# A change to a kernel

A Trainium2 kernel in Tile. Each change is traced through the code before it is run; then its result is given, and at the end why.

## The inputs

From the reference program:

~~~python
kernel_name = 'mk_adj_preln_d4_adj_128_3893f7'
~~~

The reference program's inputs, by name, type and shape:

~~~text
x: float32 [2708, 128]
adj: float32 [2708, 2708]
L1_gnn_msg_w: float32 [128, 256]
L1_gnn_msg_b: float32 [128]
L1_gnn_upd_w: float32 [128, 256]
L1_gnn_upd_b: float32 [128]
L1_gnn_ln_w: float32 [128]
L1_gnn_ln_b: float32 [128]
L2_gnn_W_msg: float32 [128, 128]
L2_gnn_b_msg: float32 [128]
L2_gnn_W_ih: float32 [384, 128]
L2_gnn_W_hh: float32 [384, 128]
L2_gnn_b_ih: float32 [384]
L2_gnn_b_hh: float32 [384]
L3_gnn_ff0_w: float32 [2, 128, 128]
L3_gnn_ff1_w: float32 [2, 128, 128]
L3_gnn_attn_w: float32 [2, 256]
L3_gnn_g1: float32 [128]
L3_gnn_b1: float32 [128]
L3_gnn_g2: float32 [128]
L3_gnn_b2: float32 [128]
~~~

## The kernel

This version passes the check below. Parts that the changes do not touch are left out, as marked.

~~~python
from contextlib import ExitStack
import concourse.bass as bass
import concourse.tile as tile
from concourse import mybir
from concourse._compat import with_exitstack
from concourse.masks import make_identity
F32 = mybir.dt.float32
BF16 = mybir.dt.bfloat16
AF = mybir.ActivationFunctionType
ALU = mybir.AluOpType
AX = mybir.AxisListType
U16 = mybir.dt.uint16
# ... lines 13 to 15 left out
P = 128
N = 2708
D = 128
NT = (N + P - 1) // P
FULL = N // P
TAIL = N - FULL * P
CH = 512
# ... lines 23 to 31 left out
GROUPS = [(t, min(4, NT - t)) for t in range(0, NT, 4)]
LIMIT = 30.0
def size(t):
    return min(P, N - t * P)
# ... lines 36 to 38 left out
def listed_layers(ctx: ExitStack, tc: tile.TileContext, x, adj, w, out, flag):
    nc = tc.nc
    const = ctx.enter_context(tc.tile_pool(name="const", bufs=1))
    small = ctx.enter_context(tc.tile_pool(name="small", bufs=3))
# ... lines 43 to 45 left out
    def bank(name):
        return ps.tile([P, CH], F32, tag="ps", name=name)
    xs = const.tile([P, NT, D], F32, name="xs")
    h = const.tile([P, NT, D], F32, name="hs")
    adjT = dram.tile([P, NT, N], F32, name="adjT")
    nc.vector.memset(xs[:, NT - 1, :], 0.0)
    nc.sync.dma_start(xs[:, 0:4, :], x[0 : 4 * P, :].rearrange("(t p) d -> p t d", p=P))
    def load_rest():
        for t, k in ((4, 8), (12, FULL - 12)):
            nc.sync.dma_start(xs[:, t : t + k, :], x[t * P : (t + k) * P, :].rearrange("(t p) d -> p t d", p=P))
        nc.sync.dma_start(xs[0:TAIL, FULL, :], x[FULL * P : N, :])
    ident = const.tile([P, P], F32, name="ident")
    make_identity(nc, ident)
    waiting = []
    def load(pool, name):
        t = pool.tile(list(w[name].shape), F32, name=name)
        waiting.append((t, w[name], {}))
        return t
    def load_columns(pool, name):
        k = w[name].shape[0] // P
        t = pool.tile([P, k], F32, name=name)
        waiting.append((t, w[name].rearrange("(k p) -> p k", p=P), dict(allow_slow_non_contiguous=True)))
# ... lines 68 to 74 left out
    def moments(src, name, pool=small):
        k = len(src)
        st = pool.tile([P, k, 6], F32, name=name + "_st")
        mv = pool.tile([P, k, 2], F32, name=name + "_mv")
        r = pool.tile([P, 4, k], F32, name=name + "_r")
        for q in range(k):
            nc.vector.bn_stats(st[:, q, :], src[q])
            nc.vector.bn_aggr(mv[:, q, :], st[:, q, :])
        nc.vector.tensor_scalar(r[:, 3, :], mv[:, :, 1], EPS, None, ALU.add)
        nc.gpsimd.tensor_tensor(r[:, 0, :], r[:, 3, :], minus_half[:, 0:k], ALU.pow)
        return mv, r
    def factors(mv, r):
        rstd, shift, tmp, ve = (r[:, q, :] for q in range(4))
        nc.vector.tensor_tensor(tmp, rstd, rstd, ALU.mult)
        nc.vector.tensor_tensor(tmp, tmp, ve, ALU.mult)
        nc.vector.tensor_scalar(tmp, tmp, -0.5, 1.5, ALU.mult, ALU.add)
        nc.vector.tensor_tensor(rstd, rstd, tmp, ALU.mult)
        nc.vector.scalar_tensor_tensor(shift, mv[:, :, 0], -1.0, rstd, op0=ALU.mult, op1=ALU.mult)
        return rstd, shift
    def scale_rows(dst, src, rstd, shift, func):
        for q in range(len(src)):
            nc.scalar.activation(dst[q], src[q], func, bias=shift[:, q : q + 1], scale=rstd[:, q : q + 1])
    def tiles_of(v, t, k):
        return [v[:, t + q, :] for q in range(k)]
    def span(t, k):
        return t * P, min(k * P, N - t * P)
    def turn(dst, p, rows, k, first=0, copy=None):
        for q in range(k):
            m = size(first + q)
            nc.tensor.transpose(p[:, q * P : q * P + m], rows(q)[0:m, :], ident[0:m, 0:m])
        n = span(first, k)[1]
        (copy or nc.vector.tensor_copy)(dst, p[:, 0:n])
    late = ctx.enter_context(tc.tile_pool(name="late", bufs=1))
    lists = ExitStack()
    keep = lists.enter_context(tc.tile_pool(name="keep", bufs=1))
# ... lines 110 to 121 left out
    nc.gpsimd.iota(count, [[1, P]], base=0, channel_multiplier=0, allow_small_or_imprecise_dtypes=True)
# ... lines 123 to 125 left out
    nc.gpsimd.tensor_copy(ident_h, ident)
    part = keep.tile([P, 1], F32, name="part")
    nc.gpsimd.iota(part, [[0, 1]], base=0, channel_multiplier=1, allow_small_or_imprecise_dtypes=True)
    before = keep.tile([P, P], BF16, name="before")
# ... lines 130 to 162 left out
    def turn_rows(g):
        t, k = GROUPS[g]
        c, n = span(t, k)
        turn(hT[:, c : c + n], bank("p_h1"), lambda q: h[:, t + q, :], k, t, nc.scalar.copy)
    def blocks_of(g):
        return 4 * g, min(4, NB - 4 * g)
    def destinations(g):
        b0, bn = blocks_of(g)
        p = bank("p_d")
# ... lines 172 to 183 left out
    def take_lead(g, rest=None):
        state["r", g] = []
        for src, dst, q0, q1, k in state.pop(("d", g)):
            r = (d_rest if rest is None else rest)[0:k, q0:q1, :]
            nc.vector.tensor_tensor(r, src, dst[0], ALU.subtract)
            state["r", g].append((r, dst))
# ... lines 190 to 193 left out
    def sum_rows(g):
        t, k = GROUPS[g]
        for q in range(t, t + k):
            junk = pool.tile([P, D], F32, name="junk")
            nc.scalar.activation(junk, xs[:, q, :], AF.Copy, accum_out=flat[:, 0, q : q + 1])
# ... lines 199 to 202 left out
    def sum_squares(g):
        t, k = GROUPS[g]
        for q in range(t, t + k):
            junk = pool.tile([P, D], F32, name="junk")
            nc.scalar.activation(
                junk, xs[:, q, :], AF.Square, bias=flat[:, 0, q : q + 1], accum_out=flat[:, 1, q : q + 1]
# ... lines 209 to 219 left out
    def normal_rows(dst, g, rstd=None, shift=None):
        t, k = GROUPS[g]
        for q in range(k):
            r, b = (flat[:, 2, t : t + k], flat[:, 0, t : t + k]) if rstd is None else (rstd, shift)
            scale_rows([dst[:, t + q, 0:D]], [xs[:, t + q, :]], r[:, q : q + 1], b[:, q : q + 1], AF.Relu)
# ... lines 225 to 233 left out
    marked = l0.enter_context(tc.tile_pool(name="l0n", bufs=8))
    turned = l0.enter_context(tc.tile_pool(name="l0t", bufs=5))
# ... lines 236 to 240 left out
    last_sums = lastp.tile([D, P + TAIL], F32, name="sums5")
# ... lines 242 to 271 left out
    def list_cut(c, s, n):
# ... lines 273 to 275 left out
        for b in range(4 * c, min(4 * c + 4, NB)):
            if b == n:
                units.append((b, nears.pop(n)[0:m, 0:m]))
# ... lines 279 to 289 left out
    def work_cut(c, s, between=()):
        steps = iter(between)
        g0, gk = GROUPS[s]
        t0, tk = GROUPS[c]
# ... lines 294 to 296 left out
        if s == 0:
            accs[c] = sump.tile([P, CH], F32, name="sums")
        dgs = []
        if c == s:
            for q in range(gk):
                m = size(g0 + q)
                e = (g0 + q) * P - lo
                dgs.append(marked.tile([P, P], F32, name="dg", bufs=4))
                nc.gpsimd.tensor_tensor(dgs[q][0:m, 0:m], a[0:m, q, e : e + m], ident[0:m, 0:m], ALU.mult)
        def products(n):
            m, w = size(n), span(t0, tk)[1]
            nc.tensor.matmul(
                accs[c][:, 0:w], h0[0:m, n, :], a[0:m, n - g0, t0 * P - lo : t0 * P - lo + w],
# ... lines 310 to 312 left out
        js = list(range(t0, t0 + tk))
        held = []
        turns = [js[q : q + 2] for q in range(0, tk, 2)] if gk < 4 == tk else [[j] for j in js]
        for js in turns:
            p = turnp.tile([P, CH], F32, name="p_T")
            k, n = size(js[0]), len(js)
            for i, j in enumerate(js):
                for q in range(gk):
                    m, e = size(g0 + q), j * P - lo
                    nc.tensor.transpose(
                        p[0:k, i * iw + q * P : i * iw + q * P + m], a[0:m, q, e : e + k], ident[0:m, 0:m]
                    )
            if not held:
                aT = turned.tile([P, 2 * CH], F32, name="aT")
            for i, j in enumerate(js):
# ... lines 328 to 333 left out
            if k < P or size(js[-1] + 1) < P or (len(held) + n) * iw > 2 * CH or js[-1] == t0 + tk - 1:
                j, n = held[0], len(held)
                written.append((
# ... lines 337 to 339 left out
            for _ in range(2 if c == 0 else 1):
# ... lines 341 to 343 left out
        for _ in steps:
# ... lines 345 to 347 left out
        for q, dg in enumerate(dgs):
# ... lines 349 to 362 left out
    def turn_sums(g):
        t, k = GROUPS[g]
        p = sums_p[g] = bank("p_s0")
        for q in range(k):
            m = size(t + q)
            nc.tensor.transpose(p[0:m, q * P : (q + 1) * P], sums_T[g][:, q * P : q * P + m], ident)
    def sums_of(g, q):
        return sums_p[g][:, q * P : (q + 1) * P]
    def spread(g):
        t, k = GROUPS[g]
        part_x = pool.tile([P, 4, D], F32, bufs=1, name="part_x")
        for q in range(k):
            nc.scalar.activation(part_x[:, q, :], sums_of(g, q), AF.Identity, scale=inv[:, t + q : t + q + 1])
            if q == k - 1:
                nc.gpsimd.tensor_tensor(xs[:, t : t + k, :], xs[:, t : t + k, :], part_x[:, 0:k, :], ALU.add)
            yield
    def add(g):
        t, k = GROUPS[g]
        invert(g)
        for q in range(k):
            m = size(t + q)
            nc.vector.scalar_tensor_tensor(
                xs[0:m, t + q, :], sums_of(g, q)[0:m, :], inv[0:m, t + q : t + q + 1], xs[0:m, t + q, :],
                op0=ALU.mult, op1=ALU.add,
            )
    def measure(g):
        state["m", g] = moments(tiles_of(xs, *GROUPS[g]), "n4")
    def rows(g):
        t, k = GROUPS[g]
        scale_rows(tiles_of(h, t, k), tiles_of(xs, t, k), *factors(*state.pop(("m", g))), AF.Relu)
# ... lines 393 to 397 left out
    nc.vector.tensor_scalar(offdiag, ident, -1.0, 1.0, ALU.mult, ALU.add)
    state["m", -1] = moments(tiles_of(xs, 0, 4), "n4")
# ... lines 400 to 486 left out
    def select_rows(t):
        sel = (selpool if t % 4 else opener).tile([P, NB, E], BF16, name="sel")
        compare(sel, ends4, ALU.is_ge)
        state[t] = dict(sel=sel, ys=[])
# ... lines 491 to 499 left out
    def fetch(t, half):
# ... lines 501 to 503 left out
            st["line"] = own_tile(t, [P, HP], F32, "line")
        if t == 0:
            y = bank("y0")[:, 0 : HB * C].rearrange("p (b c) -> p b c", c=C)
# ... lines 507 to 516 left out
        st["ys"].append(y)
    def place(t):
        st = state[t]
        lead = st["lead"]
        slot = own_tile(t, [P, NB], F32, "slot")
# ... lines 522 to 530 left out
        for half, y in enumerate(st.pop("ys")):
# ... lines 532 to 566 left out
    def project(k):
        p = projected[k] = bank("p_s") if k else sump.tile([P, CH], F32, name="sums")
# ... lines 569 to 590 left out
    for i, (c, s) in enumerate(order):
        g0, gk = GROUPS[s]
        list_cut(c, s, g0)
        if i == 0:
            state["f", 0] = factors(*state.pop(("m", -1)))
            list_cut(c, s, g0 + 1)
            state["m", 1] = moments(tiles_of(xs, *GROUPS[1]), "n4")
            list_cut(c, s, g0 + 2)
            state["f", 1] = factors(*state.pop(("m", 1)))
# ... lines 600 to 637 left out
        if c == LAST - 1:
            if s == 1:
                ranked = rank(0, FIRST, bank("p_r"))
# ... lines 641 to 654 left out
            if s == LAST - 1:
# ... lines 656 to 658 left out
                for _ in lift(LAST):
# ... lines 660 to 676 left out
    for _ in lift(LAST - 1):
# ... lines 678 to 683 left out
    waiting.append((upd_wT, w["upd_wT"], {}))
    for v, name in ((upd_b, "upd_b"), (ln_w, "ln_w"), (ln_b, "ln_b")):
        waiting.append((v, w[name].partition_broadcast(P), {}))
    W_msgT, W_ihT, W_hhT = load(late, "W_msgT"), load(late, "W_ihT"), load(late, "W_hhT")
    b_msg, b_ih, b_hh = load_columns(late, "b_msg"), load_columns(late, "b_ih"), load_columns(late, "b_hh")
    ff0T, ff0, ff1T = load(late, "ff0T"), load(late, "ff0"), load(late, "ff1T")
    attn = load_columns(late, "attn")
    gain1, shift1, gain2, shift2 = (load_columns(late, v) for v in ("g1", "b1", "g2", "b2"))
# ... lines 692 to 695 left out
    def late_weights():
# ... lines 697 to 700 left out
        for k in range(2):
            p = bank("p_w")[:, 0:2]
# ... lines 703 to 705 left out
    with (
        tc.tile_pool(name="l1i", bufs=2, reuse_waits="tile") as work,
        tc.tile_pool(name="l1w", bufs=1, reuse_waits="tile") as once,
        tc.tile_pool(name="l1s", bufs=3, reuse_waits="tile") as selpool,
        tc.tile_pool(name="l1b", bufs=3, reuse_waits="tile") as three,
        tc.tile_pool(name="l1y", bufs=2, space=PSUM, reuse_waits="tile") as ypool,
        tc.tile_pool(name="l1m", bufs=2, space=PSUM, reuse_waits="tile") as mpool,
        tc.tile_pool(name="l1p", bufs=1, space=PSUM, reuse_waits="tile") as acc,
        tc.tile_pool(name="l1r", bufs=1, space=PSUM, reuse_waits="tile") as rpool,
    ):
        def count_rows(t):
            some = work.tile([P, NB, S], BF16, name="some")
# ... lines 718 to 720 left out
        def load_late(t):
# ... lines 722 to 728 left out
            for i, (n, b) in enumerate(units):
                state["late", t].append((n, b, cols[0 : size(n), i, 0 : width(b)]))
            i = 0
            while i < len(units):
                n, b = units[i]
                k = 1
                while i + k < len(units) and units[i + k] == (n, b + k) and width(b + k) == JB:
# ... lines 736 to 749 left out
        def list_late(t, first, last):
            units = state.get(("late", t), [])[first:last]
# ... lines 752 to 757 left out
        def load_wide():
            cols = work.tile([P, AT_ONCE * JB + N - LAST * CH], F32, name="cols_a")
            cols = state["wide"] = cols[:, 0 : AT_ONCE * JB].rearrange("p (b e) -> p b e", e=JB)
            for i, (b, k) in enumerate(pieces):
                nc.sync.dma_start(
                    cols[i * TAIL : (i + 1) * TAIL, 0:k, :],
                    adj[FULL * P : N, b * JB : (b + k) * JB].rearrange("r (b e) -> r b e", e=JB),
                )
        def list_wide():
# ... lines 767 to 769 left out
            rows_of = [TAIL * sum(k > q for b, k in pieces) for q in range(WIDE)]
            for q, m in enumerate(rows_of):
                nc.vector.max(tops[0:m, q, :], cols[0:m, q, :])
            for q, m in enumerate(rows_of):
                nc.vector.max_index(tops_at[0:m, q, :], tops[0:m, q, :], cols[0:m, q, :])
            state["tops"] = tops, tops_at
        def place_wide():
            tops, tops_at = state.pop("tops")
            for i, (b, k) in enumerate(pieces):
                for dst, src in ((val, tops), (col, tops_at)):
                    nc.sync.dma_start(
                        dst[0:TAIL, NT - 1, b : b + k, :], src[i * TAIL : (i + 1) * TAIL, 0:k, :]
# ... lines 782 to 785 left out
        def put_values(t):
            st = state[t]
            for q, n in enumerate((HP, NB - HP)):
# ... lines 789 to 794 left out
        def put_more(t, k):
            st = state[t]
            for b in range(HP + (NB - HP) * (k - 1) // (GB - 1), HP + (NB - HP) * k // (GB - 1)):
                nc.scalar.activation(
                    st["put", 1][:, b - HP, :], st["mine"][:, b - HP, :], AF.Identity, scale=st["value"][:, b : b + 1]
# ... lines 800 to 815 left out
        def sources_rest(k):
# ... lines 817 to 820 left out
            for q in range(2):
                t = 2 * k + q
                nc.scalar.activation(gs[:, q, :], gs[:, q, :], AF.Identity, scale=own[:, t : t + 1])
# ... lines 824 to 856 left out
        def close_tile(t):
# ... lines 858 to 861 left out
            nc.tensor.matmul(aggs[g][:, t % 4, 0:m], gs[0:m, t % 2, :], ident[0:m, 0:m], start=False, stop=True)
            first, k = GROUPS[g]
            if t == first + k - 1:
# ... lines 865 to 873 left out
        def mix(g):
            t, k = GROUPS[g]
            p = mixed[g] = bank("p_u")
# ... lines 877 to 882 left out
        def update(g, step):
            t, k = GROUPS[g]
            if step == 0:
# ... lines 886 to 894 left out
                if whole < k:
                    nc.vector.tensor_tensor(u[0:TAIL, whole, :], pv[0:TAIL, whole, :], upd_b[0:TAIL, :], ALU.add)
                ups[g] = [u]
            u = ups[g][0]
            rows = tiles_of(u, 0, k)
            if step == 1:
                nc.scalar.activation(u[:, 0:k, :], u[:, 0:k, :], AF.Gelu)
            if step == 2:
                nc.vector.tensor_tensor(u[:, 0:k, :], u[:, 0:k, :], h[:, t : t + k, :], ALU.add)
                ups[g].append(moments(rows, "n1u"))
            if step in (3, 6):
                ups[g].append(factors(*ups[g].pop()))
            if step == 4:
                scale_rows(rows, rows, *ups[g].pop(), AF.Identity)
                for v, op in ((ln_w, ALU.mult), (ln_b, ALU.add)):
                    nc.gpsimd.tensor_tensor(u[:, 0:k, :], u[:, 0:k, :], v.unsqueeze(1).to_broadcast([P, k, D]), op)
            if step == 5:
                nc.vector.tensor_tensor(xs[:, t : t + k, :], xs[:, t : t + k, :], u[:, 0:k, :], ALU.add)
                ups[g].append(moments(tiles_of(xs, t, k), "n2"))
            if step == 7:
                scale_rows(tiles_of(h, t, k), tiles_of(xs, t, k), *ups[g].pop(), AF.Relu)
# ... lines 916 to 918 left out
        for g, (first, n) in enumerate(GROUPS[:-1]):
            at = (first + n + 1) * GB
# ... lines 921 to 925 left out
            for step, when in enumerate(steps):
                updates.setdefault(divmod(when, GB), []).append((g, step))
# ... lines 928 to 936 left out
        def period(t, opening):
            now, c, b, a = (0 <= t + q < NT for q in range(4))
            last = 0 <= t - 1 < NT
# ... lines 940 to 942 left out
            for k in range(GB):
                run(*opening.get(k, ()))
# ... lines 945 to 952 left out
                if k == 1 and last:
# ... lines 954 to 958 left out
                if k == 1 and last:
# ... lines 960 to 1023 left out
        def run(*steps):
# ... lines 1025 to 1028 left out
        run(
# ... lines 1030 to 1045 left out
    l3 = ctx.enter_context(tc.tile_pool(name="l3", bufs=1, side="right", reuse_waits="tile"))
    h3 = l3.tile([P, NT, D], F32, name="h3")
# ... lines 1048 to 1058 left out
    RUNS = ((0, 3), (3, 8), (11, 8), (19, 3))
    MOST = 8
    accs = ctx.enter_context(tc.tile_pool(name="l23p", bufs=1, space=PSUM, reuse_waits="tile"))
    clock = [0.0]
    following = []
    def follow(steps):
        following.append([steps, clock[0]])
    def spend(units):
        clock[0] += units
    def advance():
        for f in list(following):
            while f[1] <= clock[0]:
                wait = next(f[0], None)
                if wait is None:
                    following.remove(f)
                    break
                f[1] = clock[0] + wait
    ready = set()
    padded = []
    def weigh(run, unit, pool):
        c, n = span(*run)
        j, k = divmod(unit, 2)
        wt = pool.tile([P, n], F32, name="wt") if n == run[1] * P else padded[unit % len(padded)]
# ... lines 1082 to 1086 left out
    def products(run, numbers, pool, ahead, before=None):
        banks = None
# ... lines 1089 to 1091 left out
        for u in range(units + ahead):
            if u < units:
                while u // 2 not in ready:
                    spend(0.5)
                    advance()
                wts.append(weigh(run, u, pool))
# ... lines 1098 to 1100 left out
            if v == 0:
                if before:
                    before()
                banks = banks_of(run, numbers)
            r0, rn = run
            j, k = divmod(v, 2)
            wt = wts[v]
            for q in range(rn):
                s = k * rn + q
                nc.tensor.matmul(
                    banks[s // 3][:, s % 3, :], wt[:, q * P : (q + 1) * P], hv[:, j, k, :],
# ... lines 1112 to 1114 left out
            spend(0.29 * rn)
            advance()
        return banks
    def banks_of(run, numbers):
        return [
            accs.tile([P, CH], F32, tag=f"acc{b}", name="att")[:, 0 : 3 * (D + 1)].rearrange("p (s d) -> p s d", s=3)
            for b in numbers[0 : (2 * run[1] + 2) // 3]
        ]
    def in_place(run, banks):
        r0, rn = run
        sums = [banks[s // 3][:, s % 3, :] for s in range(2 * rn)]
        inv3 = out_pool.tile([P, 2 * MOST], F32, name="inv3")
        for k in range(2):
            for q0, q1 in ((0, rn - 1), (rn - 1, rn)):
                m, s = size(r0 + q1 - 1), k * rn
                if q1 > q0:
                    nc.vector.reciprocal(
                        inv3[0:m, s + q0 : s + q1], banks[s // 3][0:m, (s + q0) % 3 : (s + q1 - 1) % 3 + 1, D]
                    )
        return sums, inv3, False
    def evacuate(run, banks):
        r0, rn = run
        res = out_pool.tile([P, 2 * MOST, D + 1], F32, bufs=1, name="res")
        inv3 = out_pool.tile([P, 2 * MOST], F32, name="inv3")
        tails = (rn - 1, 2 * rn - 1) if size(r0 + rn - 1) < P else ()
        for s in tails:
            nc.gpsimd.memset(res[:, s, :], 1.0)
        s = 0
        while s < 2 * rn:
            k = min(3 - s % 3, 2 * rn - s)
            m = P
            if s in tails:
                k, m = 1, TAIL
            elif s + k - 1 in tails:
                k -= 1
            copy = nc.vector.tensor_copy if s // 3 % 3 == 2 else nc.scalar.copy
            copy(res[0:m, s : s + k, :], banks[s // 3][0:m, s % 3 : s % 3 + k, :])
            s += k
        nc.vector.reciprocal(inv3[:, 0 : 2 * rn], res[:, 0 : 2 * rn, D])
        return [res[:, s, :] for s in range(2 * rn)], inv3, True
    def close(run, sums, first):
        res, inv3, whole = sums
        k0 = min(2, run[1] - first)
        t0 = run[0] + first
        n = 2 * k0
        att = out_pool.tile([P, 4, D], F32, name="att_s")
        for s in range(n):
            i = s % 2 * run[1] + first + s // 2
            m = P if whole else size(t0 + s // 2)
            if m < P:
                nc.gpsimd.memset(att[:, s, :], 0.0)
            nc.vector.scalar_tensor_tensor(
                att[0:m, s, :], res[i][0:m, 0:D], inv3[0:m, i : i + 1], h3[0:m, t0 + s // 2, :],
                op0=ALU.mult, op1=ALU.add,
            )
        rows = tiles_of(att, 0, n)
        mv = moments(rows, "n4")
        yield 4.5
        scale_rows(rows, rows, *factors(*mv), AF.Identity)
        yield 4
        p = bank("p_aT")
        for s in range(n):
            nc.tensor.transpose(p[:, s * P : (s + 1) * P], att[:, s, :], ident)
        spend(0.25 * n)
        zT = out_pool.tile([P, 4, P], F32, name="z4T")
        nc.scalar.activation(
            zT[:, 0:n, :], p.rearrange("p (s i) -> p s i", s=4)[:, 0:n, :], AF.Identity, bias=shift2, scale=gain2
        )
        yield 1.5
        p = bank("p_o")
        for s in range(n):
            nc.tensor.matmul(
                p[:, s * D : (s + 1) * D], zT[:, s, :], ff1T[:, s % 2 * D : (s % 2 + 1) * D], start=True, stop=True
            )
        spend(0.33 * n)
        v = p.rearrange("p (q k d) -> p q k d", q=2, k=2)[:, 0:k0, :, :]
        el = out_pool.tile([P, 2, 2, D], F32, name="el")[:, 0:k0, :, :]
        po = out_pool.tile([P, 2, 2, D], F32, name="po")[:, 0:k0, :, :]
        nc.scalar.activation(el, v, AF.Relu, scale=-1.0)
        nc.scalar.activation(po, v, AF.Relu, scale=0.5)
        nc.scalar.activation(el, el, AF.Exp, scale=-1.0)
        less = out_pool.tile([P, 2, D], F32, name="less")
        nc.gpsimd.tensor_scalar(less[:, 0:k0, :], xs[:, t0 : t0 + k0, :], -1.0, None, ALU.add)
        nc.gpsimd.tensor_tensor(po[:, :, 0, :], po[:, :, 0, :], po[:, :, 1, :], ALU.add)
        nc.gpsimd.tensor_tensor(less[:, 0:k0, :], less[:, 0:k0, :], po[:, :, 0, :], ALU.add)
        yield 6
        y = out_pool.tile([P, 2, D], F32, name="y")
        nc.vector.tensor_tensor(el[:, :, 0, :], el[:, :, 0, :], el[:, :, 1, :], ALU.add)
        nc.vector.scalar_tensor_tensor(
            y[:, 0:k0, :], el[:, :, 0, :], 0.5, less[:, 0:k0, :], op0=ALU.mult, op1=ALU.add
        )
# ... lines 1206 to 1211 stand in the diff
        def fetch_half(i):
            n, q = divmod(i, 2)
            m = size(n)
            nc.sync.dma_start(seen[0:m, q, :], adj[n * P : n * P + m, q * half : (q + 1) * half])
        for i in range(2):
            fetch_half(i)
        for i in range(2 * NT):
            yield 4.2
            v = seen[0 : size(i // 2), i % 2, :]
            nc.scalar.activation(v, v, AF.Relu, scale=-1.0, accum_out=below[0 : size(i // 2), i : i + 1])
            if i + 2 < 2 * NT:
                fetch_half(i + 2)
        yield 4
        nc.vector.tensor_scalar(below, below, 0.0, None, ALU.is_gt)
        nc.vector.reduce_sum(below[:, 2 * NT : 2 * NT + 1], below[:, 0 : 2 * NT], AX.X)
        nc.vector.tensor_tensor(flag, flag, below[:, 2 * NT : 2 * NT + 1], ALU.add)
    def close_run(run, sums, apart=9):
        for first in range(0, run[1], 2):
            follow(close(run, sums, first))
            yield apart
    with (
        tc.tile_pool(name="l2a", bufs=3, reuse_waits="tile") as apool,
        tc.tile_pool(name="l2g", bufs=1, reuse_waits="tile") as pool,
        tc.tile_pool(name="l2z", bufs=2, reuse_waits="tile") as zpool,
        tc.tile_pool(name="l3v", bufs=4, reuse_waits="tile") as vpool,
    ):
        def aggregate(t0, k0, pa, j0):
            c, n = span(t0, k0)
            jn = min(PIECE, NT - j0)
            a = apool.tile([P, PIECE, CH], F32, name="a2")
            whole = jn - 1 if j0 + jn == NT else jn
            nc.sync.dma_start(a[:, 0:whole, 0:n], adjT[:, j0 : j0 + whole, c : c + n])
            if whole < jn:
                nc.sync.dma_start(a[0:TAIL, whole, 0:n], adjT[0:TAIL, NT - 1, c : c + n])
            most = min(whole, PIECE - 1)
            nc.vector.tensor_scalar(mask[:, j0 : j0 + most, c : c + n], a[:, 0:most, 0:n], 0.0, None, ALU.is_gt)
            if most < jn:
                m = size(j0 + most)
                nc.gpsimd.tensor_scalar(
                    mask[0:m, j0 + most, c : c + n], a[0:m, most, 0:n], 0.0, None, ALU.is_gt
                )
            for j in range(j0, j0 + jn):
                k = size(j)
                nc.tensor.matmul(
                    pa[:, 0:n], h[0:k, j, :], a[0:k, j - j0, 0:n], start=(j == 0), stop=(j == NT - 1)
                )
                spend(n / CH)
                advance()
        def finish_chunk(t0, k0, pa):
            c, n = span(t0, k0)
            u = n / CH
            aggc = pool.tile([D, CH], F32, tag="t2", name="aggc")
            nc.scalar.copy(aggc[:, 0:n], pa[:, 0:n])
            hc = zpool.tile([D, CH], F32, name="hc")
            turn(hc[:, 0:n], bank("p_h2"), lambda q: h[:, t0 + q, :], k0, t0, nc.scalar.copy)
            spend(u)
            for t in range(t0, t0 + k0):
# ... lines 1269 to 1272 left out
            p = bank("p_m")
            nc.tensor.matmul(p[:, 0:n], W_msgT, aggc[:, 0:n], start=True, stop=True)
            msg = pool.tile([D, CH], F32, name="msg")
            nc.scalar.activation(msg[:, 0:n], p[:, 0:n], AF.Relu, bias=b_msg[:, 0:1])
# ... lines 1277 to 1281 left out
            nc.scalar.activation(half_n[:, 0:n], ph[:, 0:n], AF.Identity, bias=half_b, scale=0.5)
# ... lines 1283 to 1285 left out
            for k in range(2):
                nc.tensor.matmul(prz[k][:, 0:n], W_ihT[:, k * D : (k + 1) * D], msg[:, 0:n], start=False, stop=True)
                nc.scalar.activation(gate[:, k, 0:n], prz[k][:, 0:n], AF.Tanh, bias=gate_b[:, k : k + 1], scale=0.5)
            nc.tensor.matmul(pi[:, 0:n], W_ihT[:, 2 * D : 3 * D], msg[:, 0:n], start=True, stop=True)
            spend(7 * u)
# ... lines 1291 to 1295 left out
            nc.scalar.activation(nn[:, 0:n], nn[:, 0:n], AF.Tanh, bias=b_ih[:, 2:3])
# ... lines 1297 to 1302 left out
            p = bank("p_y")
            whole = k0 if size(t0 + k0 - 1) == P else k0 - 1
            for q in range(k0):
                m = size(t0 + q)
                nc.tensor.transpose(p[0:m, q * D : (q + 1) * D], y[:, q * P : q * P + m], ident)
            spend(u)
            for q0, q1, m in ((0, whole, P), (whole, k0, TAIL)):
                if q1 > q0:
                    xv = xs[0:m, t0 + q0 : t0 + q1, :]
                    pv = p[0:m, q0 * D : q1 * D].rearrange("p (q d) -> p q d", d=D)
                    nc.vector.tensor_tensor(xv, xv, pv, ALU.add)
            x_rows, h_rows = tiles_of(xs, t0, k0), tiles_of(h3, t0, k0)
            mv = moments(x_rows, "n3")
            yield 6
            scale_rows(h_rows, x_rows, *factors(*mv), AF.Relu)
            yield 2
            mv = moments(h_rows, "n3z")
            yield 4
            z = zpool.tile([P, 4, D], F32, name="z3")
            scale_rows(tiles_of(z, 0, k0), h_rows, *factors(*mv), AF.Identity)
            yield 4
            zT = zpool.tile([D, CH], F32, name="z3T")
            turn(
                zT[:, 0:n], bank("p_z"), lambda q: z[:, q, :], k0, t0,
                lambda dst, src: nc.scalar.activation(dst, src, AF.Identity, bias=shift1, scale=gain1),
            )
            spend(u)
            yield 2
            for q in range(k0):
                t = t0 + q
                m = size(t)
                p = bank("p_hv")
                nc.tensor.matmul(p[0:m, 0:NX], zT[:, q * P : q * P + m], w_x, start=True, stop=True)
                spend(0.6)
                nc.scalar.activation(hv[0:m, t, :, D], p[0:m, 2 * D : 2 * D + 2], AF.Exp, scale=0.01)
                nc.scalar.activation(lift[0:m, t, :], p[0:m, 2 * D : 2 * D + 2], AF.Exp, scale=0.99)
# ... lines 1339 to 1346 left out
            nc.scalar.activation(
                own_e[:, 0 : 2 * k0].rearrange("p (k t) -> p k t", k=2),
                score[:, t0 : t0 + k0, 2:4].rearrange("p t k -> p k t"), AF.Exp, scale=-0.99,
            )
            yield 2
            p = bank("p_row")
            nc.tensor.transpose(p[0 : 2 * k0, 0:P], own_e[:, 0 : 2 * k0], ident)
            turned = pool.tile([8, P], F32, name="own_T")
            nc.scalar.copy(turned[0 : 2 * k0, :], p[0 : 2 * k0, 0:P])
            passed = wdram.tile([8, P], F32, name="own_d")
            nc.scalar.dma_start(passed[0 : 2 * k0, :], turned[0 : 2 * k0, :])
            yield 6
            for k in range(2):
                nc.scalar.dma_start(
                    row[:, k, c : c + n],
                    passed[k * k0 : (k + 1) * k0, :].rearrange("t i -> (t i)")[0:n].partition_broadcast(P),
                )
        for g, (t0, k0) in enumerate(GROUPS):
            pa = accs.tile([P, CH], F32, tag=f"acc{g % 2}", name="p_agg")
            if g == 0:
                update(LAST, 0)
                update(LAST, 1)
                update(LAST - 1, 6)
                update(LAST - 1, 7)
            for i, j0 in enumerate(range(0, NT, PIECE)):
                aggregate(t0, k0, pa, j0)
                if g > 0:
                    continue
                for step in ((2,), (3, 4), (5,), (6, 7), ())[i]:
                    update(LAST, step)
                if i == 2:
                    nc.gpsimd.memset(mask[:, NT - 1, :], 0)
            if g == 0:
                blank_rows()
                nc.vector.tensor_copy(ident_8, ident)
                late_weights()
            follow(finish_chunk(t0, k0, pa))
            advance()
        last = RUNS[0]
        banks = products(last, (0, 1), vpool, 2)
    ordered.close()
    out_pool = ctx.enter_context(tc.tile_pool(name="l3o", bufs=2))
    wide = out_pool.tile([P, 2, NT * 4], F32, name="wide")
    sv = score.rearrange("p t c -> p (t c)")
    nc.vector.tensor_scalar(wide[:, 0, :], sv, LIMIT, None, ALU.is_gt)
    nc.vector.tensor_scalar(wide[:, 1, :], sv, -LIMIT, None, ALU.is_lt)
    over = out_pool.tile([P, 1], F32, name="over3")
    nc.vector.reduce_sum(over, wide, AX.XY)
    nc.vector.tensor_tensor(flag, flag, over, ALU.add)
    for q in range(5):
        padded.append(out_pool.tile([P, RUNS[-1][1] * P], F32, tag=f"padded{q}", bufs=1, name=f"padded{q}"))
        nc.gpsimd.memset(padded[q], 0.0)
    with tc.tile_pool(name="l3w", bufs=5) as wpool, tc.manual_schedule():
        follow(look_through())
        for run, numbers in zip(RUNS[1:], ((2, 3, 4, 5, 0, 1), (2, 3, 4, 5, 0, 1), (2, 3))):
            def work_off(last=last, banks=banks):
# ... lines 1403 to 1412 stand in the diff
    const = ctx.enter_context(tc.tile_pool(name="const", bufs=1))
    small = ctx.enter_context(tc.tile_pool(name="small", bufs=4))
    ps = ctx.enter_context(tc.tile_pool(name="ps", bufs=2, space=PSUM))
    def bank(name):
        return ps.tile([P, CH], F32, tag="ps", name=name)
    xs = const.tile([P, NT, D], F32, name="xs")
    hs = const.tile([P, NT, D + 1], F32, name="hs")
    h = hs[:, :, 0:D]
    nc.vector.memset(xs[:, NT - 1, :], 0.0)
    nc.vector.memset(hs[:, :, D : D + 1], 1.0)
    nc.sync.dma_start(xs[:, 0:FULL, :], x[0 : FULL * P, :].rearrange("(t p) d -> p t d", p=P))
    nc.sync.dma_start(xs[0:TAIL, FULL, :], x[FULL * P : N, :])
    ident = const.tile([P, P], F32, name="ident")
    make_identity(nc, ident)
    offdiag = const.tile([P, P], F32, name="offdiag")
    nc.vector.tensor_scalar(offdiag, ident, -1.0, 1.0, ALU.mult, ALU.add)
    ones = const.tile([P, P], BF16, name="ones")
    nc.vector.memset(ones, 1.0)
    def load_matrix(name):
        t = const.tile(list(w[name].shape), F32, name=name)
        nc.scalar.dma_start(t, w[name])
        return t
    def load_columns(name):
        k = w[name].shape[0] // P
        t = const.tile([P, k], F32, name=name)
        nc.scalar.dma_start(t, w[name].rearrange("(k p) -> p k", p=P), allow_slow_non_contiguous=True)
        return t
    def load_rows(name):
        t = const.tile([P, w[name].shape[0]], F32, name=name)
        nc.scalar.dma_start(t, w[name].partition_broadcast(P))
        return t
    msg_wT, upd_wT = load_matrix("msg_wT"), load_matrix("upd_wT")
    W_msgT, W_ihT, W_hhT = load_matrix("W_msgT"), load_matrix("W_ihT"), load_matrix("W_hhT")
    ff0T, ff1T = load_matrix("ff0T"), load_matrix("ff1T")
    msg_b, b_msg = load_columns("msg_b"), load_columns("b_msg")
    b_ih, b_hh = load_columns("b_ih"), load_columns("b_hh")
    attn = load_columns("attn")
    upd_b, ln_w, ln_b = load_rows("upd_b"), load_rows("ln_w"), load_rows("ln_b")
    g1, b1, g2, b2 = load_rows("g1"), load_rows("b1"), load_rows("g2"), load_rows("b2")
    def over_groups(v, groups):
        return v.unsqueeze(1).to_broadcast([P, groups, D])
    def layer_norm(dst, src, groups, relu=False, gain=None, shift=None):
        with tc.tile_pool(name="ln", bufs=1) as pool:
            xc = pool.tile([P, groups, D], F32, name="ln_xc")
            sq = pool.tile([P, groups, D], F32, name="ln_sq")
            st = pool.tile([P, 4, groups], F32, name="ln_st")
            mean, var, rstd, tmp = (st[:, k, :] for k in range(4))
            nc.vector.reduce_sum(mean, src, AX.X)
            nc.vector.tensor_scalar(mean, mean, -1.0 / D, None, ALU.mult)
            nc.vector.tensor_tensor(xc, src, mean.unsqueeze(2).to_broadcast([P, groups, D]), ALU.add)
            nc.vector.tensor_tensor(sq, xc, xc, ALU.mult)
            nc.vector.reduce_sum(var, sq, AX.X)
            nc.vector.tensor_scalar(var, var, 1.0 / D, EPS, ALU.mult, ALU.add)
            nc.scalar.activation(tmp, var, AF.Sqrt)
            nc.vector.reciprocal(rstd, tmp)
            nc.vector.tensor_tensor(tmp, rstd, rstd, ALU.mult)
# ... lines 1469 to 1471 left out
            scale = rstd.unsqueeze(2).to_broadcast([P, groups, D])
            if relu:
                nc.vector.scalar_tensor_tensor(dst, xc, 0.0, scale, op0=ALU.max, op1=ALU.mult)
            elif gain is None:
                nc.vector.tensor_tensor(dst, xc, scale, ALU.mult)
            else:
                nc.vector.tensor_tensor(xc, xc, scale, ALU.mult)
                nc.vector.tensor_tensor(xc, xc, over_groups(gain, groups), ALU.mult)
                nc.vector.tensor_tensor(dst, xc, over_groups(shift, groups), ALU.add)
    def rows_to_T(dst, rows):
        for t0 in range(0, NT, 4):
            p = bank("p_rT")
            ts_ = range(t0, min(t0 + 4, NT))
            for k, t in enumerate(ts_):
                nc.tensor.transpose(p[:, k * P : k * P + size(t)], rows[0 : size(t), t, :], ident[0 : size(t), 0 : size(t)])
            c = min(4 * P, N - t0 * P)
            nc.vector.tensor_copy(dst[:, t0 * P : t0 * P + c], p[:, 0:c])
    def block_T(dst, src, n, evacuate):
        for t0 in range(0, NT, 4):
            p = bank("p_bT")
            ts_ = list(range(t0, min(t0 + 4, NT)))
            for k, t in enumerate(ts_):
                nc.tensor.transpose(p[0 : size(t), k * P : k * P + n], src[0:n, t * P : t * P + size(t)], ident[0:n, 0:n])
            pv = p.rearrange("p (k n) -> p k n", n=P)
            whole = sum(size(t) == P for t in ts_)
            evacuate(dst[:, t0 : t0 + whole, 0:n], pv[:, 0:whole, 0:n])
            if whole < len(ts_):
                evacuate(dst[0:TAIL, FULL, 0:n], pv[0:TAIL, whole, 0:n])
    layer_norm(h, xs, NT, relu=True)
    with tc.tile_pool(name="l0", bufs=3) as pool, tc.tile_pool(name="l0p", bufs=6, space=PSUM) as acc:
        G = 3
        for e0 in range(0, NT, G):
# ... lines 1504 to 1511 left out
            nc.sync.dma_start(a[0:TAIL, FULL, 0:cw], adj[FULL * P : N, c0 : c0 + cw])
            accs = [acc.tile([P, D + 1], F32, tag="acc", name="acc0") for _ in es]
            for n in range(NT):
                for k, e in enumerate(es):
# ... lines 1516 to 1522 left out
            for k, e in enumerate(es):
# ... lines 1524 to 1530 left out
                nc.vector.scalar_tensor_tensor(
                    xs[0:m, e, :], accs[k][0:m, 0:D], inv, xs[0:m, e, :], op0=ALU.mult, op1=ALU.add
                )
    layer_norm(h, xs, NT, relu=True)
    with tc.tile_pool(name="l1", bufs=1) as keep:
# ... lines 1536 to 1540 left out
        for c, n in CHUNKS:
            p = bank("p_s")
            nc.tensor.matmul(p[:, 0:n], msg_wT[:, 0, :], hT[:, c : c + n], start=True, stop=True)
            nc.scalar.activation(sT[:, c : c + n], p[:, 0:n], AF.Identity, bias=msg_b[:, 0:1])
            p = bank("p_d")
            nc.tensor.matmul(p[:, 0:n], msg_wT[:, 1, :], hT[:, c : c + n], start=True, stop=True)
            nc.vector.tensor_copy(dT[:, c : c + n], p[:, 0:n])
        with (
            tc.tile_pool(name="l1a", bufs=1) as apool,
            tc.tile_pool(name="l1s", bufs=2) as spool,
            tc.tile_pool(name="l1r", bufs=3) as rpool,
            tc.tile_pool(name="l1g", bufs=3) as gpool,
            tc.tile_pool(name="l1p", bufs=2, space=PSUM) as bpool,
        ):
            for t in range(NT):
# ... lines 1556 to 1558 left out
                parts = spool.tile([P, 3, N], BF16, name="parts")
                for k in range(3):
                    nc.gpsimd.tensor_copy(parts[0:m, k, :], a[0:m, :])
                    if k < 2:
                        nc.gpsimd.tensor_tensor(a[0:m, :], a[0:m, :], parts[0:m, k, :], ALU.subtract)
                for r0 in range(0, m, 4):
                    rows = rpool.tile([P, N], BF16, name="rows")
                    for q in range(4):
                        nc.sync.dma_start(rows[32 * q : 32 * q + 3, :], parts[r0 + q : r0 + q + 1, :, :])
                    for q in range(4):
                        i = t * P + r0 + q
                        g = gpool.tile([P, N], F32, name="g")
                        nc.scalar.activation(g, dT, AF.Gelu, bias=sT[:, i : i + 1])
# ... lines 1572 to 1590 left out
        for t in range(NT):
            m, c = size(t), t * P
            p = bank("p_u")
# ... lines 1594 to 1599 left out
        nc.vector.tensor_tensor(xs, xs, u, ALU.add)
    layer_norm(h, xs, NT, relu=True)
    with tc.tile_pool(name="l2", bufs=1) as keep:
# ... lines 1603 to 1605 left out
        bias = keep.tile([P, 2], F32, name="bias2")
        nc.vector.tensor_tensor(bias, b_ih[:, 0:2], b_hh[:, 0:2], ALU.add)
        with (
            tc.tile_pool(name="l2a", bufs=3) as apool,
            tc.tile_pool(name="l2t", bufs=2) as tpool,
            tc.tile_pool(name="l2p", bufs=2, space=PSUM) as acc,
# ... lines 1612 to 1623 left out
        with tc.tile_pool(name="l2g", bufs=2) as pool, tc.tile_pool(name="l2q", bufs=1, space=PSUM) as gates:
            for c, n in CHUNKS:
                hc = hT[:, c : c + n]
                p = bank("p_m")
                nc.tensor.matmul(p[:, 0:n], W_msgT, aggT[:, c : c + n], start=True, stop=True)
                msg = pool.tile([P, CH], F32, name="msg")
                nc.scalar.activation(msg[:, 0:n], p[:, 0:n], AF.Relu, bias=b_msg[:, 0:1])
                rz = []
                for k in range(2):
# ... lines 1633 to 1636 left out
                    nc.scalar.activation(gate[:, 0:n], p[:, 0:n], AF.Sigmoid, bias=bias[:, k : k + 1])
                    rz.append(gate)
# ... lines 1639 to 1648 left out
                nc.scalar.activation(nn[:, 0:n], nn[:, 0:n], AF.Tanh, bias=b_ih[:, 2:3])
# ... lines 1650 to 1653 left out
                for k in range((n + P - 1) // P):
                    t = c // P + k
                    m = size(t)
                    p = bank("p_y")
                    nc.tensor.transpose(p[0:m, 0:D], y[:, k * P : k * P + m], ident)
                    nc.vector.tensor_tensor(xs[0:m, t, :], xs[0:m, t, :], p[0:m, 0:D], ALU.add)
    layer_norm(h, xs, NT, relu=True)
    with tc.tile_pool(name="l3", bufs=1) as keep:
# ... lines 1662 to 1664 left out
        att = keep.tile([P, NT, 2, D], F32, name="att")
        nc.vector.memset(att[:, NT - 1, :, :], 0.0)
        with tc.tile_pool(name="l3n", bufs=1) as pre:
# ... lines 1668 to 1671 left out
            for t in range(NT):
                m = size(t)
                p = bank("p_hh")
                nc.tensor.matmul(p[0:m, 0 : 2 * D], xnT[:, t * P : t * P + m], ff0T, start=True, stop=True)
                nc.vector.tensor_copy(hh[0:m, t, :, :], p[0:m, 0 : 2 * D].rearrange("p (h d) -> p h d", h=2))
            for k in range(2):
                hhT = pre.tile([D, N], F32, name="hhT")
                for c, n in CHUNKS:
                    p = bank("p_hT")
# ... lines 1681 to 1686 left out
                for c, n in CHUNKS:
                    p = bank("p_sd")
                    nc.tensor.matmul(p[:, 0:n], spread, hhT[:, c : c + n], start=True, stop=True)
                    nc.vector.tensor_copy(dst[:, k, c : c + n], p[:, 0:n])
                for t in range(NT):
                    m = size(t)
                    p = bank("p_ss")
# ... lines 1694 to 1697 left out
        with (
            tc.tile_pool(name="l3a", bufs=2) as apool,
            tc.tile_pool(name="l3e", bufs=3) as epool,
            tc.tile_pool(name="l3t", bufs=2) as tpool,
            tc.tile_pool(name="l3p", bufs=2, space=PSUM) as acc,
        ):
            for t in range(NT):
# ... lines 1705 to 1710 left out
                for k in range(2):
# ... lines 1712 to 1721 left out
                    nc.scalar.activation(ev, ev, AF.Identity, bias=s)
                    nc.vector.scalar_tensor_tensor(ev, ev, 0.01, ev, op0=ALU.mult, op1=ALU.max)
                    nc.scalar.activation(ev, ev, AF.Exp, bias=low, accum_out=total)
# ... lines 1725 to 1733 left out
                    nc.vector.scalar_tensor_tensor(
                        att[0:m, t, k, :], p[0:m, :], inv, h[0:m, t, :], op0=ALU.mult, op1=ALU.add
                    )
        av = att.rearrange("p t k d -> p (t k) d")
        layer_norm(av, av, 2 * NT, gain=g2, shift=b2)
        with tc.tile_pool(name="l3o", bufs=3) as pool:
            for t in range(NT):
                m = size(t)
                p = bank("p_aT")
                for k in range(2):
                    nc.tensor.transpose(p[:, k * P : k * P + m], att[0:m, t, k, :], ident[0:m, 0:m])
# ... lines 1745 to 1747 left out
                p = bank("p_o")
                for k in range(2):
                    nc.tensor.matmul(
                        p[0:m, k * D : (k + 1) * D], aT[:, k * P : k * P + m], ff1T[:, k * D : (k + 1) * D],
# ... lines 1752 to 1754 left out
                el = pool.tile([P, 2 * D], F32, name="el")
                po = pool.tile([P, 2 * D], F32, name="po")
                nc.vector.tensor_scalar(el[0:m, :], v, 0.0, None, ALU.min)
                nc.vector.tensor_scalar(po[0:m, :], v, 0.0, None, ALU.max)
                nc.scalar.activation(el[0:m, :], el[0:m, :], AF.Exp)
                nc.vector.scalar_tensor_tensor(el[0:m, :], el[0:m, :], -1.0, po[0:m, :], op0=ALU.add, op1=ALU.add)
                nc.vector.tensor_tensor(el[0:m, 0:D], el[0:m, 0:D], el[0:m, D : 2 * D], ALU.add)
                nc.vector.scalar_tensor_tensor(
                    xs[0:m, t, :], el[0:m, 0:D], 0.5, xs[0:m, t, :], op0=ALU.mult, op1=ALU.add
                )
                nc.sync.dma_start(out[t * P : t * P + m, :], xs[0:m, t, :])
def kernel(**inputs):
# ... lines 1767 to 1774 left out
    laid_out = {
# ... lines 1776 to 1791 left out
        "ff1T": heads_T(inputs["L3_gnn_ff1_w"]),
# ... lines 1793 to 1805 left out
    with tile.TileContext(nc) as tc:
        with tc.tile_pool(name="flag", bufs=1) as pool:
# ... lines 1808 to 1810 left out
            with tc.tile_pool(name="flagp", bufs=1, space=PSUM) as one:
# ... lines 1812 to 1821 left out
~~~

## The check

Each version is built for the chip and then run in the instruction-level simulator with its race detector on. The run must end, and the outputs must be finite and agree with the reference within bounds. A version can fail by a data race, a semaphore race, a deadlock, NaN or inf, wrong values, a read of memory that it has not written, or a refusal by the build. The simulator fills memory that was never written with NaN and refuses most reads of bytes that still belong to an earlier tile. Tile gives a tile its slot at its first write; tiles of one tag take their slots in the order in which the code first writes them, while other ready work may be reordered; a deadlock over slots is found when the kernel is built.

## Change 1, to the kernel above

~~~diff
--- before.py
+++ after.py
@@ -1206,6 +1206,69 @@
         for q in range(k0):
             m, i = size(t0 + q), (t0 + q) * P
             nc.sync.dma_start(out[i : i + m, :], y[0:m, q, :])
+    def close_last(run, sums):
+        res, inv3, _ = sums
+        t0, rn = run
+        parts = [(first, k0, out_pool.tile([P, 4, D], F32, name="att_s")) for first, k0 in ((0, 2), (2, 1))]
+        less = [out_pool.tile([P, 2, D], F32, name="less")[:, 0:k0, :] for _, k0, _ in parts]
+        nc.gpsimd.memset(parts[1][2][:, 0:2, :], 0.0)
+        for (first, k0, _), v in zip(parts, less):
+            nc.gpsimd.tensor_scalar(v, xs[:, t0 + first : t0 + first + k0, :], -1.0, None, ALU.add)
+        mvs = []
+        for first, k0, att in parts:
+            for s in range(2 * k0):
+                i = s % 2 * rn + first + s // 2
+                m = size(t0 + first + s // 2)
+                nc.vector.scalar_tensor_tensor(
+                    att[0:m, s, :], res[i][0:m, 0:D], inv3[0:m, i : i + 1], h3[0:m, t0 + first + s // 2, :],
+                    op0=ALU.mult, op1=ALU.add,
+                )
+            mvs.append(moments(tiles_of(att, 0, 2 * k0), "n4"))
+        (fa, fb), (ra, rb) = (factors(*mv) for mv in mvs), (tiles_of(att, 0, 2 * k0) for _, k0, att in parts)
+        scale_rows(ra, ra, *fa, AF.Identity)
+        for q, row_b in enumerate(rb):
+            nc.vector.tensor_scalar(row_b, row_b, fb[0][:, q : q + 1], fb[1][:, q : q + 1], ALU.mult, ALU.add)
+        while following:
+            spend(1)
+            advance()
+        turned = []
+        for first, k0, att in parts:
+            p = bank("p_aT")
+            n = 2 * k0
+            for s in range(n):
+                nc.tensor.transpose(p[:, s * P : (s + 1) * P], att[:, s, :], ident)
+            zT = out_pool.tile([P, 4, P], F32, name="z4T")
+            nc.scalar.activation(
+                zT[:, 0:n, :], p.rearrange("p (s i) -> p s i", s=4)[:, 0:n, :], AF.Identity, bias=shift2, scale=gain2
+            )
+            turned.append(zT)
+        heads = []
+        for (first, k0, att), zT in zip(parts, turned):
+            p = bank("p_o")
+            for s in range(2 * k0):
+                nc.tensor.matmul(
+                    p[:, s * D : (s + 1) * D], zT[:, s, :], ff1T[:, s % 2 * D : (s % 2 + 1) * D], start=True, stop=True
+                )
+            v = p.rearrange("p (q k d) -> p q k d", q=2, k=2)[:, 0:k0, :, :]
+            el = out_pool.tile([P, 2, 2, D], F32, name="el")[:, 0:k0, :, :]
+            po = out_pool.tile([P, 2, 2, D], F32, name="po")[:, 0:k0, :, :]
+            nc.vector.tensor_scalar(el, v, 0.0, None, ALU.min)
+            nc.scalar.activation(po, v, AF.Relu, scale=0.5)
+            nc.scalar.activation(el, el, AF.Exp)
+            heads.append((el, po))
+        ys = [out_pool.tile([P, 2, D], F32, name="y")[:, 0:k0, :] for _, k0, _ in parts]
+        (el, po), (el_b, po_b) = heads
+        base, base_b = less
+        nc.gpsimd.tensor_tensor(po[:, :, 0, :], po[:, :, 0, :], po[:, :, 1, :], ALU.add)
+        nc.gpsimd.tensor_tensor(base, base, po[:, :, 0, :], ALU.add)
+        nc.vector.tensor_tensor(el[:, :, 0, :], el[:, :, 0, :], el[:, :, 1, :], ALU.add)
+        nc.vector.tensor_tensor(po_b[:, :, 0, :], po_b[:, :, 0, :], po_b[:, :, 1, :], ALU.add)
+        nc.vector.tensor_tensor(base_b, base_b, po_b[:, :, 0, :], ALU.add)
+        nc.vector.scalar_tensor_tensor(ys[0], el[:, :, 0, :], 0.5, base, op0=ALU.mult, op1=ALU.add)
+        nc.sync.dma_start(out[t0 * P : (t0 + 2) * P, :].rearrange("(t p) d -> p t d", p=P), ys[0])
+        nc.vector.tensor_tensor(el_b[:, :, 0, :], el_b[:, :, 0, :], el_b[:, :, 1, :], ALU.add)
+        nc.vector.scalar_tensor_tensor(ys[1], el_b[:, :, 0, :], 0.5, base_b, op0=ALU.mult, op1=ALU.add)
+        nc.sync.dma_start(out[(t0 + 2) * P : N, :], ys[1][0:TAIL, 0, :])
     def look_through():
         half = N // 2
         seen = h.rearrange("p t d -> p (t d)")[:, 0:N].rearrange("p (q e) -> p q e", q=2)
@@ -1403,10 +1466,7 @@
                 follow(close_run(last, evacuate(last, banks)))
             banks = products(run, numbers, wpool, 3, work_off)
             last = run
-        follow(close_run(last, in_place(last, banks), 2))
-        while following:
-            spend(1)
-            advance()
+        close_last(last, in_place(last, banks))
 @with_exitstack
 def dense_layers(ctx: ExitStack, tc: tile.TileContext, x, adj, w, out):
     nc = tc.nc
~~~

### Trace

1. The diff, hunk by hunk.
 - Hunk 1 adds `close_last(run, sums)`. It creates two tiles each of tags `att_s`, `less`, `z4T`, `el`, `po` and `y` in `out_pool` (`bufs=2`), uses `n4` tiles in `small`, takes `bank("p_aT")` and `bank("p_o")` twice each, and sends two DMAs to `out`.
 - Its middle holds `while following: spend(1); advance()`, which emits the remaining steps of earlier generators.
 - Hunk 2 removes `follow(close_run(last, in_place(last, banks), 2))` and the drain loop after it, and calls `close_last(last, in_place(last, banks))` instead.

2. Shapes. The last run is (19, 3), so `t0 = 19`, `rn = 3`, and the parts are (0, 2) and (2, 1). TAIL = 2708 - 21*128 = 20. For part 0, s = 0..3 gives i = s%2*3 + s//2 = 0, 3, 1, 4 with m = 128. For part 1, s = 0, 1 gives i = 2, 5 with m = 20. `in_place` writes `inv3` columns 0, 1, 3, 4 on 128 rows and 2, 5 on 20 rows. Every `inv3` read is covered.

3. Do tail rows read unwritten bytes? `nc.gpsimd.memset(parts[1][2][:, 0:2, :], 0.0)` fills all 128 partitions of the two used rows before the 20-row writes. `moments` and the transposes then read finite data. `xs[:, NT - 1, :]` was memset at the start, so `less` is filled on 128 rows for t = 21. This closes.

4. Arithmetic. The old form is exp(-relu(-v)), which equals exp(min(v, 0)). `nc.vector.tensor_scalar(el, v, 0.0, None, ALU.min)` followed by Exp gives the same value. y = 0.5*(sum of exps) + (x - 1) + 0.5*(sum of relus), as before. The new row scaling on VectorE takes `fb[0]` and `fb[1]` columns as [P, 1] fp32 scalars. The Trainium skill's VectorE page lets two pointer scalars of one dtype stand in one instruction. The DMAs write rows 19*128 to 21*128 and then 2688 to 2708 from 20 partitions. The values hold.

5. Engines and memory. The `nc.gpsimd` lines touch `att`, `less`, `po`, `xs`, all SBUF. Reads of `v` in PSUM come from VectorE and ScalarE. No GpSimd operand is in PSUM. This closes.

6. Slots. Does an earlier `close` still hold tiles when `close_last` begins? That depends on `clock`, so the last run is run by hand. Per v, `products` does `spend(0.29 * rn)` = 0.87, then `advance()`. With 22 row tiles and two heads there are 44 units. `work_off` does `follow(close_run(last, evacuate(last, banks)))` at v = 0, for the run (11, 8): four closers, 9 apart. Set the clock to 0 there.
 - 0.87: `close_run` follows closer 0 and is next due at 9.87. 1.74: closer 0 starts, due 6.24. 6.96: it scales, due 10.96.
 - 10.44: closer 1 is followed, next due 19.44. 11.31: closer 0 transposes, `spend(0.25 * n)` = 1 gives 12.31, due 13.81; closer 1 starts, due 16.81.
 - 14.05: closer 0 does `p_o`, `spend(0.33 * n)` = 1.32 gives 15.37, due 21.37. 17.11: closer 1 scales, due 21.11. 19.72: closer 2 is followed, next due 28.72.
 - 20.59: closer 2 starts, due 25.09. 21.46: closer 0 ends; closer 1 transposes, 22.46, due 23.96. 24.20: closer 1 does `p_o`, 25.52, due 31.52; closer 2 scales, due 29.52.
 - 29.00: closer 3 is followed. 29.87: closer 2 transposes, 30.87, due 32.37; closer 3 starts, due 35.37. 31.74: closer 1 ends. 32.61: closer 2 does `p_o`, 33.93, due 39.93. 35.67: closer 3 scales, due 39.67.
 - 40.02: closer 2 ends; closer 3 transposes, 41.02, due 42.52. 42.76: closer 3 does `p_o`, 44.08, and `yield 6` makes it due at 50.08.

7. Where does the run end? Extra spends are 4*(1 + 1.32) = 9.28. All 44 trips reach 44*0.87 + 9.28 = 47.56, which is below 50.08. Closer 3 is therefore suspended after writing `el`, `po` and `less`, before `nc.vector.scalar_tensor_tensor(y[:, 0:k0, :], ..., less[:, 0:k0, :], ...)`. Its last read of `less` has not been emitted. The margin is 2.5 units, about three trips.

8. Which tags does `close_last` first-write before its drain loop? `att_s`: closer 3 already transposed its tile, so both slots can come free. `inv3`: the two slots take closer 3's tile and the new one. `el`, `po`, `z4T` and `y` are first written after `while following`, so closer 3's reads come earlier in the code. `less` is written before the loop, twice.

9. `less` in detail. Closer 2 used one slot and ended at 40.02. Closer 3 holds the other. The first `nc.gpsimd.tensor_scalar(v, xs[...], -1.0, None, ALU.add)` takes closer 2's slot. The second needs closer 3's slot, which frees only after closer 3's final VectorE read. No third slot exists under `bufs=2`.

10. Can that VectorE read come first? It is emitted by the later `advance()`. The region stands under `tc.manual_schedule()`, whose name and hand-kept clock indicate that emitted order is kept. In that order GpSimd stops at the second `less`. Behind it on GpSimd is the `ALU.pow` of `moments`. On VectorE, `factors(*mv)` needs that power, and closer 3's add to `y` is behind `factors`. The skill's PSUM page calls the VectorE and GpSimdE queues strict FIFO. So GpSimd waits for VectorE and VectorE waits for GpSimd: a cycle. If the scheduler could pull closer 3's ready work forward, the slot would free.

11. Did the removed code have this? `follow(close_run(..., 2))` wrote `less` only in each closer's third phase, ten units after start, after closer 3 (due within three spends) had finished. The new lines write it at the start instead.

12. Remaining places. `ps` banks: closer 3 has emitted its PSUM reads of `p_o`, and the new `p_aT` and `p_o` tiles are each read by instructions emitted before a further reuse needs them to be gone. `turned` holds two `z4T` tiles for two slots. These close.

13. Weighing. Values, shapes and operands hold. The one fault is three live `less` tiles in two slots, with the releasing read placed after the third first write. It should be found as a slot deadlock at build. The uncertainty is whether the manual schedule keeps emitted order, and a few left-out lines of `products`.

Verdict before the run: it deadlocks (chance of passing: 23 in 100).

### Result

The version deadlocked.

~~~text
DeadlockException: Deadlock detected!
Tile less_12394 (needed by I-12397, InstTensorScalarPtr from kernel.py::1216) is waiting for a slot of tag 'less' (without tag= or offset=, a tile's tag is its name) of pool 'l3o' (bufs=2); all of that tag's slots are held by less_12369, less_12393.
If the tiles on a line above must be live at the same time, raise bufs= for their tag or give some of them another tag.
  line 1866, in kernel: with tile.TileContext(nc) as tc:
~~~

## Trying a fix

Step 9 found this: line 1216 is the `tensor_scalar` filling the second early `less`. Tile less_12394 waits while less_12393, `close_last`'s first, and less_12369, closer 3's, hold both slots of 'l3o'. Step 10 gives the order. Both first writes must follow the drain loop.

~~~diff
--- before.py
+++ after.py
@@ -1211,8 +1211,5 @@
         t0, rn = run
         parts = [(first, k0, out_pool.tile([P, 4, D], F32, name="att_s")) for first, k0 in ((0, 2), (2, 1))]
-        less = [out_pool.tile([P, 2, D], F32, name="less")[:, 0:k0, :] for _, k0, _ in parts]
         nc.gpsimd.memset(parts[1][2][:, 0:2, :], 0.0)
-        for (first, k0, _), v in zip(parts, less):
-            nc.gpsimd.tensor_scalar(v, xs[:, t0 + first : t0 + first + k0, :], -1.0, None, ALU.add)
         mvs = []
         for first, k0, att in parts:
@@ -1232,4 +1229,7 @@
             spend(1)
             advance()
+        less = [out_pool.tile([P, 2, D], F32, name="less")[:, 0:k0, :] for _, k0, _ in parts]
+        for (first, k0, _), v in zip(parts, less):
+            nc.gpsimd.tensor_scalar(v, xs[:, t0 + first : t0 + first + k0, :], -1.0, None, ALU.add)
         turned = []
         for first, k0, att in parts:
~~~

After the drain, closer 3's last read of `less` is already emitted, so two slots serve the two new tiles. No space is added and the values of `xs` used are unchanged. The `att_s` memset precedes the stuck write on GpSimd, so its slots seem sound; `el`, `po`, `z4T` and `y` already follow the drain. A hidden second fault in the new tail, such as a bank or a race, is the remaining risk, and looks small. Chance of passing: 87 in 100.

The patched version passed the check.

The pass confirms that moving the `less` writes behind `while following` removes the deadlock for the check; the patched version was not run on a chip. It cures the fault but adds more order than needed. "Both first writes must follow the drain loop" is false: less_12393 had its slot, so the second alone had to move. The patch moves the first early GpSimd write as well, without need. That less_12369 is closer 3's rests on a hand-run clock with left-out lines.

## Why change 1 failed

The deciding rule comes from the message: tiles of one tag that are live at the same time may not outnumber its `bufs`. A new first write needs a slot whose last read can come before it, and here that read was emitted behind it. Before the change, each closer wrote `less` only just before its `yield 6`, at least ten units after its start. By the hand-run clock, closer 3 had then emitted its last read before either closer of the last run wrote `less`, so those two closers had a slot each.

On a chip. The build stops while the instructions are being ordered, so no program exists and nothing reaches a chip.

The trace in hindsight. The forecast before the first run was right. Steps 8 to 10 decided it and hold.

Step 11 miscounts one thing: `close` writes `less` after its third yield, so in its fourth phase and not its third. The ten units (4.5 + 4 + 1.5) are right, and closer 3, due at 50.08 with the clock at 47.56, ends on the third `spend(1)`, before any new closer writes `less`, so the conclusion of step 11 stands.

The deadlock settles the doubt of step 10 for these lines: the releasing read was not pulled forward. The pass of the patched version agrees. Steps 6 and 7 rested partly on left-out lines of `products`.

To carry over. When a tail under manual scheduling is rewritten to write its tiles earlier, count for each tag the tail's own live tiles together with those still held by suspended generators. Where they outnumber `bufs`, check that the last reads of the older tiles are emitted before the first write that needs their slot.
